# A change to a kernel

A Trainium2 kernel in raw Bass for eight cores. Each change is traced through the code before it is run; then its result is given, and at the end why.

## The inputs

From the reference program:

~~~python
kernel_name = 'mk_conv_preact_d2_conv_nchw512_ab1c07'
_drawn_inputs = setup_inputs
def setup_inputs(seed: int = 0):
    np.random.seed(seed)
    _w = jnp.asarray
    def _rec_inputs():
        import jax
        import jax.numpy as jnp
        _gk = jax.random.key(seed)
        x = -0.0002928 + 1 * jax.random.normal(jax.random.fold_in(_gk, 1), (8, 512, 32, 32), jnp.float32)
        return x
    x = _rec_inputs()
    def _L0_conv_setup():
        import jax, jax.numpy as jnp
        import numpy as np
        DIM = 512
        NUM_HEADS = 8
        KEY_DIM = 64
        VALUE_DIM = 64
        key = jax.random.key(seed)
        k1, k2, k3, k4, k5 = jax.random.split(key, 5)
        s = DIM ** (-0.5)
        x = jax.random.normal(k1, (8, DIM, 32, 32), dtype=jnp.float32)
        query_proj = jax.random.normal(k2, (NUM_HEADS, KEY_DIM, DIM), dtype=jnp.float32) * s
        key_proj = jax.random.normal(k3, (DIM, KEY_DIM), dtype=jnp.float32) * s
        value_proj = jax.random.normal(k4, (DIM, VALUE_DIM), dtype=jnp.float32) * s
        out_proj = jax.random.normal(k5, (DIM, NUM_HEADS, VALUE_DIM), dtype=jnp.float32) * s
        return {'x': x, 'query_proj': query_proj, 'key_proj': key_proj, 'value_proj': value_proj, 'out_proj': out_proj}
    _L0_conv_all = _L0_conv_setup()
    _L0_conv_in = {k: v for k, v in _L0_conv_all.items() if k in ('query_proj', 'key_proj', 'value_proj', 'out_proj', )}
    del _L0_conv_all
    def _L1_conv_setup():
        import jax, jax.numpy as jnp
        import numpy as np
        key = jax.random.key(seed)
        k1, k2, k3, k4, k5 = jax.random.split(key, 5)
        B, Cin, H, W = (64, 512, 28, 28)
        Cout, Rout, Rin, KH, KW = (512, 128, 128, 3, 3)
        scale = 0.05
        return {'x': jax.random.normal(k1, (B, Cin, H, W), dtype=jnp.float32), 'first_factor': jax.random.normal(k2, (Rin, Cin), dtype=jnp.float32) * scale, 'core_tensor': jax.random.normal(k3, (Rout, Rin, KH, KW), dtype=jnp.float32) * scale, 'last_factor': jax.random.normal(k4, (Cout, Rout), dtype=jnp.float32) * scale, 'bias': jax.random.normal(k5, (Cout,), dtype=jnp.float32) * scale}
    _L1_conv_all = _L1_conv_setup()
    _L1_conv_in = {k: v for k, v in _L1_conv_all.items() if k in ('first_factor', 'core_tensor', 'last_factor', 'bias', )}
    del _L1_conv_all
    return {
        "x": x,
        "L0_conv_query_proj": _L0_conv_in["query_proj"],
        "L0_conv_key_proj": _L0_conv_in["key_proj"],
        "L0_conv_value_proj": _L0_conv_in["value_proj"],
        "L0_conv_out_proj": _L0_conv_in["out_proj"],
        "L1_conv_first_factor": _L1_conv_in["first_factor"],
        "L1_conv_core_tensor": _L1_conv_in["core_tensor"],
        "L1_conv_last_factor": _L1_conv_in["last_factor"],
        "L1_conv_bias": _L1_conv_in["bias"],
    }
def setup_inputs(seed=0):
    import zlib
    import numpy as np
    out = dict(_drawn_inputs(seed))
    spreads = {}
    factors = {}
    for name, (base, spread) in spreads.items():
        noise = np.random.default_rng([zlib.crc32(name.encode()), seed]).standard_normal(out[name].shape)
        drawn = base * np.exp(spread * noise) if base else spread * noise
        out[name] = jnp.asarray(drawn.astype(out[name].dtype))
    for name, factor in factors.items():
        out[name] = (out[name] * factor).astype(out[name].dtype)
    return out
~~~

## The kernel

This version passes the check below. Parts that the changes do not touch are left out, as marked.

~~~python
from contextlib import ExitStack
import concourse.bass as bass
from concourse import mybir
F32 = mybir.dt.float32
F32R = mybir.dt.float32r
ALU = mybir.AluOpType
ACT = mybir.ActivationFunctionType
AX = mybir.AxisListType
P = 128
HALF = 512
EPS = 1e-5
def build_program(nc, x, kvq_w, query_w, out_w, first_w, core_w, last_w, bias_w, out):
    _, C, HGT, WID = x.shape
    N = HGT * WID
    CT = C // P
    PAIRS = 1 + query_w.shape[1]
    RANK = last_w.shape[0]
    TAPS = core_w.shape[1] // RANK
    KW = 3
    HALVES = N // HALF
    GROUP = C // 32
    KD = 64
    assert HALVES == 2 and WID == 32 and RANK == P and PAIRS * P == C and TAPS == KW * KW
    UNITS = PAIRS * HALVES
    SUBS = 2 * UNITS
    MT = N // P
# ... lines 27 to 30 left out
    PARTS = 2 * HALVES
    PADW, PADH = WID + 2, HGT + 2
    ROWS = HALF // WID
    BLK = HALF // 2
    BROKEN = SUBS - 2
    QUERIES_AT = {(2 * u - 3, 3): u for u in range(3, UNITS)}
# ... lines 37 to 43 stand in the diff
    FINISHED_LOW_AT = {(15, 0): 0, (15, 1): 1}
    CENTRE_AT, CENTRED_LOW_AT = {(14, 3): 0, (15, 1): 1}, {(15, 0): 0, (15, 2): 1}
    OUT_WEIGHTS_AT = {(2 * p + 6, 0): p for p in range(PAIRS)}
    CORE_WEIGHTS_AT = {(0, 3): 0, (1, 1): 1, (1, 3): 2}
# ... lines 48 to 50 left out
    LAST_WITHIN = {(1, 5): 0, (1, 8): 1, (2, 5): 4, (2, 8): 5}
    LAST_AFTER = [(), (2, 3), range(6, RESULTS)]
    ADDED_BY_POOL = (6, 7)
# ... lines 54 to 60 stand in the diff
        def sb(name, shape, dt=F32):
            return ctx.enter_context(nc.sbuf_tensor(name, shape, dt))
        def sem(name):
            return ctx.enter_context(nc.semaphore(name))
        x1 = sb("x1", [P, CT, N])
        xh, xl = sb("xh", [P, CT, N], F32R), sb("xl", [P, CT, N], F32R)
        qa = sb("qa", [P, 2, 2, HALF], F32R)
        qb = sb("qb", [P, 2, 2, HALF], F32R)
        qs = sb("qs", [P, 2, 2, HALF], F32R)
        ka, kb = sb("ka", [P, N], F32R), sb("kb", [P, N], F32R)
        v1, v2 = sb("v1", [P, MT, P], F32R), sb("v2", [P, MT, P], F32R)
        pf = sb("pf", [P, 2, N])
        ph, pl = sb("ph", [P, 2, N], F32R), sb("pl", [P, 2, N], F32R)
        oth, otl = sb("oth", [P, CT, N], F32R), sb("otl", [P, CT, N], F32R)
        osum = sb("osum", [P, 2, HALF])
        rbc = sb("rbc", [P, 2, HALF])
        onorm = sb("onorm", [P, HALF])
        kvqh, kvql = sb("kvqh", [P, CT, 2 * P], F32R), sb("kvql", [P, CT, 2 * P], F32R)
        wqh, wql = sb("wqh", [P, PAIRS - 1, CT, P], F32R), sb("wql", [P, PAIRS - 1, CT, P], F32R)
        w1h, w1l = sb("w1h", [P, CT, P], F32R), sb("w1l", [P, CT, P], F32R)
        w2h, w2l = sb("w2h", [P, TAPS, P], F32R), sb("w2l", [P, TAPS, P], F32R)
# ... lines 82 to 90 stand in the diff
        nmax = sb("nmax", [P, 2, QT], F32R)
# ... lines 92 to 99 stand in the diff
        last_kept = [pf[:, 0, 0:HALF // 2], pf[:, 0, HALF // 2:HALF]]
        rect_wide = [core_raw[:, i * QT // 2:(i + 1) * QT // 2, :].rearrange("p a b -> p (a b)").rearrange(
            "p (t n) -> p t n", t=QT) for i in range(2)]
        late_centred, onorm_late = wo_raw[:, 0:CT - 1, :], wo_raw[:, PAIRS - 1, :]
# ... lines 104 to 107 left out
        st = ctx.enter_context(nc.psum_tensor("st", [P, 2, 2, HALF], F32))
        ob = ctx.enter_context(nc.psum_tensor("ob", [P, 2, HALF], F32))
        ring = ctx.enter_context(nc.psum_tensor("ring", [P, 2, HALF], F32))
        st_bank = [st[:, 0, 0, :], st[:, 0, 1, :], st[:, 1, 0, :], st[:, 1, 1, :]]
        kv_bank = st_bank[0:2]
        v_bank = ob[:, 0, :].rearrange("p (m n) -> p m n", n=KD)
        first_max_bank = [st_bank[2], st_bank[3], ob[:, 0, :]]
        sums_bank = ob[:, 0, :].rearrange("p (t n) -> p t n", t=QT)
        rec_bank = [ob[0:KD, 0, :], ob[0:KD, 1, :]]
# ... lines 117 to 123 stand in the diff
        class Norm:
            def __init__(self, name, batches):
# ... lines 126 to 142 stand in the diff
                self.centred_done = sem(name + "_centred_done")
                self.low_pool = sem(name + "_low_pool")
                self.w_hi = sem(name + "_w_hi")
# ... lines 146 to 153 stand in the diff
        kv_made, k_hi, k_lo, kb_done, kv_kept = (sem(n) for n in ("kv_made", "k_hi", "k_lo", "kb_done", "kv_kept"))
        v_turned, v_hi, v_lo = sem("v_turned"), sem("v_hi"), sem("v_lo")
        ring_made, max_read = sem("ring_made"), sem("max_read")
        k_lo_pool = sem("k_lo_pool")
# ... lines 158 to 208 left out
        def ring_bank(item):
            if item[:2] == ("max", 0):
                return first_max_bank[item[2] % 3]
            if item == ("queries", 2):
                return ob[:, 1, :]
            return ring[:, place[item] % 2, :]
# ... lines 215 to 220 left out
        def three_pass(pe, bank, hi_lo_pairs, first=True, final=True):
# ... lines 222 to 230 left out
        def late_slot(t, i):
            return t[:, PAIRS - 1, HALF + i * BLK:HALF + (i + 1) * BLK]
# ... lines 233 to 248 left out
        def piece(n):
            return n // HALVES, half(n % HALVES)
# ... lines 251 to 259 left out
        @block.sync
        def _(sp):
# ... lines 262 to 275 stand in the diff
                row = sub_queries(qb, slice(KD, KD + 1), s).bitcast(F32)
                if s < BROKEN:
                    sp.dma_start(row, nmax[:, s % 2, :].bitcast(F32)).then_inc(max_row, 16)
                else:
                    for a in range(2):
                        sp.dma_start(row[:, a, :], nmax[:, s % 2, 2 * a:2 * a + 2].bitcast(F32)).then_inc(max_row, 16)
            def spread_queries_high(u):
                sp.wait_ge(q_hi, u)
                for a in range(2):
                    src = qs[a * 64:a * 64 + 64, u % 2, 0, :].bitcast(F32)
                    sp.dma_start(qa[0:64, u % 2, a, :].bitcast(F32), src).then_inc(q_spread[a], 16)
                    sp.dma_start(qa[64:128, u % 2, a, :].bitcast(F32), src).then_inc(q_spread[a], 16)
            def spread_queries_low(u):
                sp.wait_ge(q_lo, u)
                for a in range(2):
                    sp.dma_start(qb[0:64, u % 2, a, :].bitcast(F32), qs[a * 64:a * 64 + 64, u % 2, 1, :].bitcast(F32)
                                 ).then_inc(ql_spread, 16)
            max_to_row(0)
# ... lines 294 to 299 stand in the diff
                    spread_queries_low(2)
                if (s - 1, 3) in QUERIES_AT:
# ... lines 302 to 305 left out
                if 1 <= s <= BROKEN:
                    r = (s - 1) % 2
                    sp.wait_ge(o_kept, s)
                    sp.dma_start(sumt[:, r, :], osum[64:65, r, :]).then_inc(sums_turned, 16)
                    sp.wait_ge(rec_done, s)
                    sp.dma_start(bounce[r:r + 1, :].rearrange("o (p c) -> (o p) c", c=QT), rect[:, r, :]
                                 ).then_inc(rec_stored, 16)
                    sp.wait_ge(rec_stored, s * 16)
                    if s == 1:
                        sp.wait_ge(v_lo, 1)
                    sp.dma_start(rbc[0:64, r, :], bounce[r:r + 1, :].to_broadcast([64, HALF])
                                 ).then_inc(rec_spread, 16)
            for n, count in STORED_BY_SYNC:
                sp.wait_ge(last_done, ADDED_BY_DVE.index(n + count - 1) + 1)
                store(sp, n, count)
            sp.wait_ge(out_stored, (len(STORED_BY_SYNC) + 1) * 16)
            sp.wait_ge(max_row, max_rows(SUBS))
            for a in range(2):
                sp.wait_ge(q_spread[a], (UNITS - 1) * 32)
            sp.wait_ge(ql_spread, (UNITS - 1) * 32)
        @block.gpsimd
        def _(pool):
            pool.memset(v1[:].bitcast(F32), 1.0).then_inc(ones_ready, 1)
            pool.memset(neg_avg[:], -1.0 / (GROUP * PARTS)).then_inc(consts_ready, 1)
            pool.wait_ge(consts_ready, 1)
            blocks = neg_avg[:].rearrange("p (g j) -> p g j", j=GROUP)
            pool.affine_select(out=blocks, in_=blocks, compare_op=ALU.is_ge, fill=0.0, base=0,
                               pattern=[[-GROUP, P // GROUP], [0, GROUP]], channel_multiplier=1
                               ).then_inc(consts_ready, 1)
            pool.wait_ge(consts_ready, 2)
            pool.affine_select(out=blocks, in_=blocks, compare_op=ALU.is_ge, fill=0.0, base=GROUP - 1,
# ... lines 337 to 353 stand in the diff
                if c > 0:
                    pool.wait_ge(norm.low_pool, c)
                pool.tensor_scalar(dst, x1[:, c, half(1)], norm.neg_mean[:, c:c + 1], 1.0, ALU.add, ALU.mult
                                   ).then_inc(norm.centred_done, 1)
            def centred_low(norm, c, src):
                pool.wait_ge(norm.centred_done, c + 1)
                pool.wait_ge(norm.high_done, 2 * c + 2)
                pool.tensor_tensor(xl[:, c, half(1)], src, xh[:, c, half(1)].bitcast(F32), ALU.subtract
                                   ).then_inc(norm.low_pool, 1)
            def centre_late(c):
                pool.wait_ge(n2.mean_kept, c + 1)
                pool.tensor_scalar(late_centred[:, c, :], x1[:, c, half(1)], n2.neg_mean[:, c:c + 1], 1.0,
                                   ALU.add, ALU.mult).then_inc(n2.centred_done, 1)
            def split(dst_hi, dst_lo, src, hi_done, lo_done, n):
                pool.tensor_scalar(dst_hi, src, 1.0, 0.0, ALU.mult, ALU.add).then_inc(hi_done, 1)
                pool.wait_ge(hi_done, n)
                pool.tensor_tensor(dst_lo, src, dst_hi.bitcast(F32), ALU.subtract).then_inc(lo_done, 1)
            def normalise(t):
# ... lines 372 to 379 left out
                pool.tensor_tensor(onorm[rows, :], osum[0:64, t % 2, :], rbc[0:64, t % 2, :], ALU.mult
# ... lines 381 to 383 left out
            inverse_deviation(n1, 0)
            centred_low(n1, 0, centred)
            centre(n1, 1, centred)
            centred_low(n1, 1, centred)
            inverse_deviation(n1, 1)
# ... lines 389 to 395 stand in the diff
                               ALU.subtract).then_inc(k_lo_pool, 1)
            pool.wait_ge(q_hi, 1)
            pool.wait_ge(q_kept, 1)
            pool.tensor_tensor(qs[:, 1, 1, :], q_full, qs[:, 1, 0, :].bitcast(F32), ALU.subtract).then_inc(q_lo, 1)
            pool.wait_ge(v_hi, 1)
            pool.wait_ge(v_kept, 1)
            pool.tensor_tensor(v2[:, :, 0:KD], v_full, v1[:, :, 0:KD].bitcast(F32), ALU.subtract).then_inc(v_lo, 1)
            for g in range(G):
# ... lines 404 to 408 left out
                cols = slice(HALF, 2 * HALF)
                pool.tensor_tensor(pl[:, g % 2, cols], pf[:, g % 2, cols],
                                   ph[:, g % 2, cols].bitcast(F32), ALU.subtract).then_inc(low_pool, 1)
# ... lines 412 to 414 left out
                if step in CORE_WEIGHTS_AT:
                    n = CORE_WEIGHTS_AT[step]
                    pool.wait_ge(core_loaded, 16)
                    split(w2h[:, 3 * n:3 * n + 3], w2l[:, 3 * n:3 * n + 3], core_raw[:, 3 * n:3 * n + 3],
                          core_hi, core_lo, n + 1)
                if step in OUT_WEIGHTS_AT:
                    p = OUT_WEIGHTS_AT[step]
                    pool.wait_ge(ring_made, made["queries", PAIRS + p])
# ... lines 423 to 426 left out
                if step in GVAR_AT:
                    inverse_deviation(n2, GVAR_AT[step])
                if step in CENTRE_AT:
                    centre_late(CENTRE_AT[step])
                if step in CENTRED_LOW_AT:
                    c = CENTRED_LOW_AT[step]
                    centred_low(n2, c, late_centred[:, c, :])
# ... lines 434 to 438 left out
            inverse_deviation(n2, 2)
            centred_low(n2, 2, late_centred[:, 2, :])
            inverse_deviation(n2, 3)
            for i, n in enumerate(ADDED_BY_POOL):
                _, _, tile, _ = result(n)
                pool.wait_ge(last_copied, i + 1)
                pool.tensor_tensor(tile, last_kept[i], tile, ALU.add).then_inc(last_pool, 1)
        @block.scalar
        def _(act):
            def hi(dst, src, s):
                act.activation(dst, src, ACT.Copy).then_inc(s, 1)
            def centred_high(norm, c, halves=range(HALVES)):
                act.wait_ge(norm.mean_kept, norm.batch_of(c) + 1)
                for j in halves:
                    act.activation(xh[:, c, half(j)], x1[:, c, half(j)], ACT.Identity,
                                   bias=norm.neg_mean[:, c:c + 1]).then_inc(norm.high_done, 1)
            def scaled_high(norm, c, dst, src):
                act.activation(dst, src, ACT.Copy, scale=norm.rstd[:, c:c + 1]).then_inc(norm.w_hi, 1)
            def queries_high(u):
# ... lines 458 to 462 left out
                        act.wait_ge(q_spread[a], (u - 2) * 32)
                hi(tokens(qs[:, u % 2, 0, :]), pixels(ring_bank(item)), q_hi)
# ... lines 465 to 482 stand in the diff
                               ).then_inc(wq_hi, 1)
            act.wait_ge(ring_made, made["queries", 0])
            first_queries_high(0, slice(0, KD))
            for j in range(HALVES):
# ... lines 487 to 492 left out
            for j in range(HALVES):
# ... lines 494 to 498 left out
            hi(tokens(q_full), pixels(ring_bank(("queries", 1))), q_kept)
# ... lines 500 to 503 left out
            def keep_outputs(s):
# ... lines 505 to 507 left out
                hi(osum[:, s % 2, :], ob[:, s % 2, :], o_kept)
            for s in range(SUBS):
                for k in range(STEPS):
                    g = s * STEPS + k
                    if k == 2 and s >= 1:
# ... lines 513 to 519 stand in the diff
                    scores = st[:, g % 2, :, :].rearrange("p a b -> p (a b)")
                    act.activation(pf[:, g % 2, :], scores, ACT.Exp).then_inc(exp_full, 1)
# ... lines 522 to 530 left out
                    if (s, k) in FACTOR_HIGH_AT:
                        c = FACTOR_HIGH_AT[s, k]
                        act.wait_ge(first_loaded, 16)
                        act.wait_ge(n2.rstd_done, c + 1)
                        scaled_high(n2, c, w1h[:, c, :], first_raw[:, c, :])
                    for c, j in PIXELS_HIGH_AT.get((s, k), ()):
                        centred_high(n2, c, (j,))
# ... lines 538 to 542 left out
            for c in range(2, CT):
                centred_high(n2, c)
                act.wait_ge(n2.rstd_done, c + 1)
                scaled_high(n2, c, w1h[:, c, :], first_raw[:, c, :])
            for j in range(HALVES):
# ... lines 548 to 556 left out
            for i, n in enumerate(ADDED_BY_POOL):
                _, c, _, bank = result(n)
                act.wait_ge(last_made, n + 1)
                act.activation(last_kept[i], bank, ACT.Identity, bias=bias_col[:, c:c + 1]).then_inc(last_copied, 1)
            act.wait_ge(last_pool, len(ADDED_BY_POOL))
            store(act, ADDED_BY_POOL[0], len(ADDED_BY_POOL))
        @block.tensor
# ... lines 564 to 581 stand in the diff
                    if item[2] >= 3:
                        pe.wait_ge(max_read, item[2] - 2)
# ... lines 584 to 587 left out
                kind, *rest = ring_items[n - 2]
                if item == ("max", 1, 0):
                    pe.wait_ge(q0_lo, 2)
                elif item == ("max", 1, 1):
                    pe.wait_ge(q_kept, 1)
                elif kind == "queries":
                    pe.wait_ge(q_lo, rest[0])
                elif kind == "max":
                    pe.wait_ge(max_read, 2 * QT * rest[0] + rest[1] + 1)
# ... lines 597 to 603 stand in the diff
                pair, j = unit_at(u)
                mm = three_pass(pe, ring_bank(("queries", u)),
# ... lines 606 to 618 left out
            def max_scores(s, n):
# ... lines 620 to 630 left out
                pe.matmul(ring_bank(item), max_queries(s, t),
                          ka[:, half(j)], start=True, stop=True).then_inc(ring_made, 1)
            def scores(g, i):
# ... lines 634 to 636 left out
                if i == 0 and g == 0:
                    pe.wait_ge(kb_done, HALVES)
                bank = st[:, g % 2, i, :]
# ... lines 640 to 650 left out
            def outputs(g, i):
                s, m = g // STEPS, 2 * (g % STEPS) + i
                bank, cols = ob[:, s % 2, :], half(i)
# ... lines 654 to 659 left out
                pe.matmul(bank, v1[:, m, :], ph[:, g % 2, cols], start=(m == 0), stop=False)
                pe.matmul(bank, v2[:, m, :], ph[:, g % 2, cols], start=False, stop=False)
                pe.wait_ge((low_dve, low_pool)[i], g + 1)
                mm = pe.matmul(bank, v1[:, m, :], pl[:, g % 2, cols], start=False, stop=(m == MT - 1))
                if i == 1:
                    mm.then_inc(av_made, 1)
            def project_out(n, bank, pairs):
                tok = slice(n * P, (n + 1) * P)
                return three_pass(pe, bank, [(oth[:, p, tok], otl[:, p, tok], *query_weights(p))
                                             for p in pairs], pairs[0] == 0, pairs[-1] == PAIRS - 1)
            def first_factor_tile(c):
                pe.wait_ge(n2.w_hi, c + 1)
# ... lines 672 to 685 left out
                            mm.then_inc(y_made, 1)
            def warm_up(times, bank):
# ... lines 688 to 723 stand in the diff
                    if (s, n) == (0, 0):
                        pe.wait_ge(k_lo, 1)
# ... lines 726 to 728 left out
                else:
                    pe.wait_ge(kv_kept, HALVES)
# ... lines 731 to 734 left out
            def late_bank(n):
                return ring_bank(("partial", n)) if n < 6 else st_bank[n - 6]
# ... lines 737 to 750 left out
            for g in range(G + LAG):
# ... lines 752 to 774 left out
                if (s, k) in PROJECT_AT:
                    n = PROJECT_AT[s, k]
                    ring_bank_free(("project", n))
                    pe.wait_ge(o_lo, PAIRS)
                    pe.wait_ge(wo_lo, PAIRS)
                    project_out(n, ring_bank(("project", n)), range(PAIRS)).then_inc(ring_made, 1)
                if (s, k) in PARTIAL_AT:
                    n = PARTIAL_AT[s, k]
                    ring_bank_free(("partial", n))
                    pe.wait_ge(o_lo, PAIRS + 2)
# ... lines 785 to 789 left out
                if (s, k) == (SUBS, 0):
                    pe.wait_ge(o_lo, PAIRS + 3)
# ... lines 792 to 800 left out
            def last_pair(n):
                project_out(n, late_bank(n), range(PAIRS - 1, PAIRS)).then_inc(op_made, 1)
# ... lines 803 to 826 left out
            def last_factor(n):
                p, c, _, bank = result(n)
# ... lines 829 to 837 left out
                pe.matmul(bank, w3h[:, w], zh[:, pixels], start=True, stop=False)
                pe.matmul(bank, w3l[:, w], zh[:, pixels], start=False, stop=False)
                if c == 0:
                    pe.wait_ge(z_lo, p + 1)
                pe.matmul(bank, w3h[:, w], zl[:, pixels], start=False, stop=True).then_inc(last_made, 1)
# ... lines 843 to 846 left out
            pe.wait_ge(core_lo, len(CORE_WEIGHTS_AT))
            for p, (start, length) in enumerate(PIECES):
                bank = z_bank[p][:, 0:length]
                for t in range(TAPS):
                    if p == 0 and t % (2 * KW) == 0:
                        pe.wait_ge(y_hi, t // (2 * KW) + 1)
                    pe.matmul(bank, w2h[:, t, :], tap(t, yh, p), start=(t == 0), stop=False)
                    pe.matmul(bank, w2l[:, t, :], tap(t, yh, p), start=False, stop=False)
                    if (p, t) in LAST_WITHIN:
                        last_factor(LAST_WITHIN[p, t])
                for t in range(TAPS):
                    if p == 0 and t % (2 * KW) == 0:
                        pe.wait_ge(y_lo, t // (2 * KW) + 1)
                    mm = pe.matmul(bank, w2h[:, t, :], tap(t, yl, p), start=False, stop=(t == TAPS - 1))
# ... lines 861 to 864 left out
        def _(dve):
            def lo(dst, full, high, s):
                return dve.tensor_tensor(dst, full, high.bitcast(F32), ALU.subtract).then_inc(s, 1)
            def statistics(norm, n):
# ... lines 869 to 885 stand in the diff
            def variance(norm, b, bank):
                t = norm.batches[b]
                dve.wait_ge(norm.var_made, b + 1)
# ... lines 889 to 897 stand in the diff
                                         xh[:, c, half(j)].bitcast(F32), ALU.add, ALU.subtract
                                         ).then_inc(norm.low_dve, 1)
            def scaled_low(norm, c, dst, src, high):
                dve.wait_ge(norm.rstd_done, norm.batch_of(c) + 1)
                dve.wait_ge(norm.w_hi, c + 1)
                dve.scalar_tensor_tensor(dst, src, norm.rstd[:, c:c + 1], high.bitcast(F32), ALU.mult, ALU.subtract
                                         ).then_inc(norm.w_lo, 1)
            def first_weights_low(c):
                scaled_low(n1, c, kvql[:, c, :], kvq_raw[:, c, :], kvqh[:, c, :])
            def queries_low(u):
# ... lines 908 to 911 left out
                lo(tokens(qs[:, u % 2, 1, :]), pixels(ring_bank(("queries", u))), tokens(qs[:, u % 2, 0, :]), q_lo)
            def first_queries_low(a):
                rows = slice(a * KD, a * KD + KD)
                dve.wait_ge(q0_hi, 2 * a + 1)
                lo(tokens(qb[0:KD, 0, a, :]), pixels(ring_bank(("queries", 0))[rows]), tokens(qa[rows, 0, a, :]), q0_lo)
# ... lines 917 to 920 left out
            def reduce_max(s, n):
# ... lines 922 to 926 left out
                dve.tensor_reduce(nmax2[:, t, j:j + 1], ring_bank(item), AX.X, ALU.max,
                                  negate=True).then_inc(max_read, 1)
            def join_max(s):
# ... lines 930 to 932 left out
                dve.tensor_reduce(nmax[:, s % 2, :], nmax2[:], AX.X, ALU.min).then_inc(max_done, 1)
            def low(g):
# ... lines 935 to 937 left out
                    dve.wait_ge(av_made, g - 1)
                lo(pl[:, g % 2, 0:HALF], pf[:, g % 2, 0:HALF], ph[:, g % 2, 0:HALF], low_dve)
# ... lines 940 to 968 stand in the diff
            dve.wait_ge(q0_hi, 1)
            dve.tensor_copy(qa[KD:P, 0, 0, :], qa[0:KD, 0, 0, :].bitcast(F32)).then_inc(q0_copied, 1)
# ... lines 971 to 979 left out
            def finished_low(c):
                scaled_low(n2, c, w1l[:, c, :], first_raw[:, c, :], w1h[:, c, :])
                centred_low(n2, c)
            def late_reciprocal(i):
# ... lines 984 to 986 left out
                dve.tensor_copy(rect_wide[i], rect[:, i, :].rearrange("p (t n) -> p t n", n=1).to_broadcast([P, QT, KD])
                                ).then_inc(late_rec_wide, 1)
            def late_normalised(i):
                dve.wait_ge(late_rec_spread, i + 1)
                for a in range(2):
                    mm = dve.tensor_tensor(onorm_late[a * KD:(a + 1) * KD, i * BLK:(i + 1) * BLK],
                                           osum[0:KD, i, a * BLK:(a + 1) * BLK], rec_bank[i][:, a * BLK:(a + 1) * BLK],
                                           ALU.mult)
                mm.then_inc(late_norm, 1)
            def late_low(i):
                dve.wait_ge(o_hi, UNITS + i)
                dve.tensor_tensor(late_slot(otl, i), onorm_late[:, i * BLK:(i + 1) * BLK],
                                  late_slot(oth, i).bitcast(F32), ALU.subtract).then_inc(o_lo, 1)
            for s in range(SUBS + 1):
                for k in range(STEPS):
# ... lines 1002 to 1021 left out
                    if (k == 2 and s >= 4 and s % 2 == 0 and s < SUBS) or (s, k) == (SUBS - 1, 3):
                        u = (s - 4) // 2 if s < SUBS - 1 else UNITS - 2
                        dve.wait_ge(o_hi, u + 1)
                        dve.tensor_tensor(unit_slot(otl, u), onorm[:], unit_slot(oth, u).bitcast(F32), ALU.subtract
# ... lines 1026 to 1031 left out
                    if (s, k) in PROJECT_AT:
                        n = PROJECT_AT[s, k]
                        c, cols = piece(n)
                        dve.wait_ge(ring_made, made["project", n])
                        dve.tensor_tensor(x1[:, c, cols], ring_bank(("project", n)), x1[:, c, cols], ALU.add
                                          ).then_inc(x1_done, 1)
                    if (s, k) in STATS_AT:
# ... lines 1039 to 1048 stand in the diff
                        finished_low(FINISHED_LOW_AT[s, k])
            def add_attention(n):
                c, cols = piece(n)
                dve.wait_ge(op_made, n - 3)
                dve.tensor_tensor(x1[:, c, cols], late_banks[n - 4], x1[:, c, cols], ALU.add).then_inc(x1_done, 1)
# ... lines 1054 to 1056 left out
            late_banks = [ring_bank(("partial", 4)), ring_bank(("partial", 5)), st_bank[0], st_bank[1]]
            add_attention(4)
            late_reciprocal(1)
            add_attention(5)
            late_statistics(4)
# ... lines 1062 to 1078 stand in the diff
            scaled_low(n2, 3, w1l[:, 3, :], first_raw[:, 3, :], w1h[:, 3, :])
            for j in range(HALVES):
                dve.wait_ge(y_hi, j + 1)
# ... lines 1082 to 1085 left out
            for n in ADDED_BY_DVE:
                p, c, tile, bank = result(n)
                dve.wait_ge(last_made, n + 1)
                dve.scalar_tensor_tensor(tile, bank, bias_col[:, c:c + 1], tile, ALU.add, ALU.add).then_inc(last_done, 1)
# ... lines 1090 to 1092 left out
def kernel(x, L0_conv_query_proj, L0_conv_key_proj, L0_conv_value_proj, L0_conv_out_proj,
# ... lines 1094 to 1098 left out
    dim = x.shape[1]
    tiles = dim // P
    def rows_to_partitions(w):
        return np.ascontiguousarray(w.reshape(w.shape[0] // P, P, -1).transpose(1, 0, 2))
    query = np.asarray(L0_conv_query_proj).reshape(tiles, P, tiles, P)
    core = np.asarray(L1_conv_core_tensor)
    weights = {
        "kvq_w": rows_to_partitions(np.concatenate([np.asarray(L0_conv_key_proj), np.asarray(L0_conv_value_proj),
# ... lines 1107 to 1109 left out
        "first_w": rows_to_partitions(np.asarray(L1_conv_first_factor).T),
        "core_w": np.ascontiguousarray(core.transpose(1, 2, 3, 0)).reshape(core.shape[1], -1),
# ... lines 1112 to 1123 left out
~~~

## The check

Each version is built for the chip and then run in the instruction-level simulator with its race detector on. The run must end, and the outputs must be finite and agree with the reference within bounds. A version can fail by a data race, a semaphore race, a deadlock, NaN or inf, wrong values, a read of memory that it has not written, or a refusal by the build. The simulator fills memory that was never written with NaN and refuses most reads of bytes that still belong to an earlier tile.

## Change 1, to the kernel above

~~~diff
--- before.py
+++ after.py
@@ -37,7 +37,6 @@
     PROJECT_AT = {(12, 2): 0, (13, 0): 1, (13, 2): 2, (14, 0): 3}
     PARTIAL_AT = {(15, 0): 4, (15, 1): 5}
     STATS_AT = {(12, 3): 0, (13, 1): 1, (13, 3): 2, (14, 1): 3}
-    MSUM_AT = {(13, 1): 0, (14, 1): 1}
     MEAN_AT, SPREAD_AT = {(13, 2): 0, (14, 2): 1}, {(13, 2): 0, (14, 2): 1}
     VAR_AT, GVAR_AT = {(13, 3): 0, (14, 3): 1}, {(13, 3): 0, (14, 3): 1}
     FACTOR_HIGH_AT, PIXELS_HIGH_AT = {(14, 3): 0, (15, 1): 1}, {(14, 3): [(0, 0)], (15, 0): [(0, 1), (1, 0)], (15, 1): [(1, 1)]}
@@ -54,7 +53,7 @@
     STORED_BY_SYNC = [(0, 1), (1, 1), (2, 1), (3, 1), (4, 2), (8, 2), (10, 2)]
     Z_LOW_AFTER = {1: 1, 5: 2}
     ADDED_BY_DVE = [n for n in range(RESULTS) if n not in ADDED_BY_POOL]
-    WARM_BEFORE_MEAN, WARM_BEFORE_VARIANCE, WARM_BEFORE_PRODUCTS = (12, 4), 4, 2
+    WARM_FIRST, WARM_BESIDE_NORM = 13, (2, 3, 2, 2, 3, 2)
     WARM_BEFORE_FIRST_FACTOR = 2
     ctx = ExitStack()
     with ctx:
@@ -82,9 +81,9 @@
         w3h, w3l = sb("w3h", [P, C], F32R), sb("w3l", [P, C], F32R)
         wo_raw = sb("wo_raw", [P, PAIRS, C])
         core_raw = sb("core_raw", [P, TAPS, P])
-        first_raw = sb("first_raw", [P, CT, P])
         ident = sb("ident", [P, P])
-        neg_avg = sb("neg_avg", [P, P])
+        neg_avg, avg_var = sb("neg_avg", [P, P]), sb("avg_var", [P, P])
+        eps_part = sb("eps_part", [P, 2 * PARTS])
         bias_col = sb("bias_col", [P, CT])
         neg_half = sb("neg_half", [P, CT])
         nmax2 = sb("nmax2", [P, QT, 2])
@@ -92,8 +91,11 @@
         sumt, rect = sb("sumt", [P, 2, QT]), sb("rect", [P, 2, QT])
         wq_raw = pf[:].rearrange("p a b -> p (a b)")[:, 0:(PAIRS - 1) * C].rearrange(
             "p (q t n) -> p q t n", q=PAIRS - 1, t=CT)
+        wq_scaled = pf[:].rearrange("p a b -> p (a b)")[:, (PAIRS - 1) * C:(PAIRS - 1) * (C + P)].rearrange(
+            "p (q n) -> p q n", q=PAIRS - 1)
         kvq_raw = rbc[:].rearrange("p a b -> p (a b)").rearrange("p (t n) -> p t n", t=CT)
         last_raw = onorm[:]
+        first_raw = core_raw[:, CT:2 * CT, :]
         v_full, q_full = rbc[:, 0, :].rearrange("p (m n) -> p m n", n=KD), rbc[:, 1, :]
         kv_full = osum[:].rearrange("p a b -> p (a b)")
         centred = osum[:, 0, :]
@@ -117,7 +119,7 @@
         y_bank, z_bank = [ob[:, 0, :], ob[:, 1, :]], [*st_bank[0:2], ring[:, 0, :]]
         last_bank = [st_bank[2], st_bank[3], ob[:, 0, :], ob[:, 1, :]]
         x_loaded = [sem(f"x{c}_loaded") for c in range(CT)]
-        kvq_loaded, wq_loaded = sem("kvq_loaded"), sem("wq_loaded")
+        kvq_loaded, wq_loaded = [sem(f"kvq{h}_loaded") for h in range(2)], sem("wq_loaded")
         last_loaded, core_loaded = sem("last_loaded"), sem("core_loaded")
         first_loaded, wo_loaded, bias_loaded = sem("first_loaded"), sem("wo_loaded"), sem("bias_loaded")
         ones_ready, consts_ready = sem("ones_ready"), sem("consts_ready")
@@ -126,17 +128,14 @@
                 self.batches = [slice(*b) for b in batches]
                 self.stats = sb(name + "_stats", [P, CT, PARTS, 3])
                 self.dmean, self.spread = (sb(name + n, [P, CT, PARTS]) for n in ("_dm", "_sp"))
-                self.msum, self.neg_mean, self.vsum, self.gvar, self.rstd = (
-                    sb(name + n, [P, CT]) for n in ("_ms", "_gm", "_vs", "_gv", "_rs"))
+                self.neg_mean, self.vsum, self.rstd = (sb(name + n, [P, CT]) for n in ("_gm", "_vs", "_rs"))
                 self.stat_done = sem(name + "_stat_done")
-                self.msum_done = sem(name + "_msum_done")
                 self.mean_made = sem(name + "_mean_made")
                 self.mean_kept = sem(name + "_mean_kept")
                 self.dev_done = sem(name + "_dev_done")
                 self.spread_done = sem(name + "_spread_done")
                 self.var_made = sem(name + "_var_made")
                 self.vsum_done = sem(name + "_vsum_done")
-                self.var_kept = sem(name + "_var_kept")
                 self.rstd_done = sem(name + "_rstd_done")
                 self.high_done = sem(name + "_high_done")
                 self.low_dve = sem(name + "_low_dve")
@@ -146,8 +145,9 @@
                 self.w_lo = sem(name + "_w_lo")
             def batch_of(self, c):
                 return next(b for b, t in enumerate(self.batches) if t.start <= c < t.stop)
-        n1, n2 = Norm("n1", [(0, 2), (2, 4)]), Norm("n2", [(0, 1), (1, 2), (2, 3), (3, 4)])
-        wq_hi, wq_lo = sem("wq_hi"), sem("wq_lo")
+        n1, n2 = Norm("n1", [(0, 2), (2, 3), (3, 4)]), Norm("n2", [(0, 1), (1, 2), (2, 3), (3, 4)])
+        avg_ready = sem("avg_ready")
+        wq_hi, wq_lo, wq_full, wq_lo_pool = (sem(n) for n in ("wq_hi", "wq_lo", "wq_full", "wq_lo_pool"))
         wo_hi, wo_lo = sem("wo_hi"), sem("wo_lo")
         core_hi, core_lo = sem("core_hi"), sem("core_lo")
         last_hi, last_lo = sem("last_hi"), sem("last_lo")
@@ -262,14 +262,19 @@
             def load_x(c):
                 sp.dma_start(x1[:, c, :].rearrange("p (o n) -> p o n", o=1),
                              x[0:1, c * P:(c + 1) * P].rearrange("o p h w -> p o (h w)")).then_inc(x_loaded[c], 16)
-            for c in range(CT):
+            def load_weights(h):
+                sp.dma_start(kvq_raw[:, 2 * h:2 * h + 2, :],
+                             kvq_w.rearrange("p (t n) -> p t n", t=CT)[:, 2 * h:2 * h + 2, :] if len(kvq_w.shape) == 2
+                             else kvq_w[:, 2 * h:2 * h + 2, :]).then_inc(kvq_loaded[h], 16)
+            for c in range(CT - 1):
                 load_x(c)
-            sp.dma_start(kvq_raw, kvq_w).then_inc(kvq_loaded, 16)
+            load_weights(0)
+            load_x(CT - 1)
+            load_weights(1)
             sp.dma_start(wq_raw, query_w).then_inc(wq_loaded, 16)
             sp.dma_start(last_raw, last_w).then_inc(last_loaded, 16)
             sp.dma_start(core_raw[:].rearrange("p t n -> p (t n)"), core_w).then_inc(core_loaded, 16)
             sp.dma_start(wo_raw[:], out_w).then_inc(wo_loaded, 16)
-            sp.dma_start(first_raw[:], first_w).then_inc(first_loaded, 16)
             sp.dma_start(bias_col[:], bias_w).then_inc(bias_loaded, 16)
             def max_to_row(s):
                 sp.wait_ge(max_done, s + 1)
@@ -294,6 +299,9 @@
             spread_queries_high(1)
             spread_queries_low(1)
             for s in range(SUBS + 1):
+                if s == 4:
+                    sp.wait_ge(core_lo, len(CORE_WEIGHTS_AT))
+                    sp.dma_start(first_raw, first_w).then_inc(first_loaded, 16)
                 if s == 2:
                     sp.wait_ge(st_made, 2 * STEPS)
                     spread_queries_high(2)
@@ -337,17 +345,18 @@
                                pattern=[[GROUP, P // GROUP], [0, GROUP]], channel_multiplier=-1
                                ).then_inc(consts_ready, 1)
             pool.memset(neg_half[:], -0.5).then_inc(consts_ready, 1)
+            pool.memset(eps_part[:], EPS * N / PARTS).then_inc(consts_ready, 1)
             pool.memset(ident[:], 0.0).then_inc(consts_ready, 1)
-            pool.wait_ge(consts_ready, 5)
+            pool.wait_ge(consts_ready, 6)
             pool.affine_select(out=ident[:], in_=ident[:], compare_op=ALU.not_equal, fill=1.0, base=0,
                                pattern=[[-1, P]], channel_multiplier=1).then_inc(consts_ready, 1)
             pool.memset(v2[:].bitcast(F32), 0.0).then_inc(consts_ready, 1)
             pool.memset(kb[:].bitcast(F32), 1.0).then_inc(consts_ready, 1)
-            pool.wait_ge(consts_ready, 8)
+            pool.wait_ge(consts_ready, 9)
             def inverse_deviation(norm, b):
                 t = norm.batches[b]
-                pool.wait_ge(norm.var_kept, b + 1)
-                pool.tensor_tensor(norm.rstd[:, t], norm.gvar[:, t], neg_half[:, t], ALU.pow
+                pool.wait_ge(norm.vsum_done, b + 1)
+                pool.tensor_tensor(norm.rstd[:, t], norm.vsum[:, t], neg_half[:, t], ALU.pow
                                    ).then_inc(norm.rstd_done, 1)
             def centre(norm, c, dst):
                 pool.wait_ge(norm.mean_kept, norm.batch_of(c) + 1)
@@ -389,7 +398,19 @@
             centre(n1, 2, centred)
             centred_low(n1, 2, centred)
             centre(n1, 3, centred)
+            inverse_deviation(n1, 2)
             centred_low(n1, 3, centred)
+            pool.wait_ge(wq_loaded, 16)
+            for c in range(2, CT):
+                if c > 2:
+                    pool.wait_ge(wq_lo_pool, c - 2)
+                pool.tensor_scalar(wq_scaled, wq_raw[:, :, c, :], n1.rstd[:, c:c + 1], 1.0, ALU.mult, ALU.mult
+                                   ).then_inc(wq_full, 1)
+                pool.wait_ge(wq_full, c - 1)
+                pool.wait_ge(wq_hi, c + 1)
+                pool.tensor_tensor(wql[:, :, c, :], wq_scaled, wqh[:, :, c, :].bitcast(F32), ALU.subtract
+                                   ).then_inc(wq_lo_pool, 1)
+            pool.wait_ge(wq_lo_pool, CT - 2)
             pool.wait_ge(k_hi, 2)
             pool.wait_ge(kv_kept, 1)
             pool.tensor_tensor(ka[KD:P, half(1)], kv_full[0:KD, half(1)], ka[0:KD, half(1)].bitcast(F32),
@@ -465,18 +486,19 @@
             def first_queries_high(a, rows):
                 hi(tokens(qa[rows, 0, a, :]), pixels(ring_bank(("queries", 0))[a * 64:a * 64 + 64]), q0_hi)
             def first_weights_high(c):
-                act.wait_ge(kvq_loaded, 16)
+                act.wait_ge(kvq_loaded[c // 2], 16)
                 act.wait_ge(n1.rstd_done, n1.batch_of(c) + 1)
                 scaled_high(n1, c, kvqh[:, c, :], kvq_raw[:, c, :])
+            act.wait_ge(consts_ready, 3)
+            act.activation(avg_var[:], neg_avg[:], ACT.Copy, scale=-float(PARTS) / N).then_inc(avg_ready, 1)
             centred_high(n1, 0)
             centred_high(n1, 1, (0,))
             first_weights_high(0)
             centred_high(n1, 1, (1,))
             first_weights_high(1)
-            centred_high(n1, 2)
-            centred_high(n1, 3)
-            first_weights_high(2)
-            first_weights_high(3)
+            for c in range(2, CT):
+                centred_high(n1, c)
+                first_weights_high(c)
             act.wait_ge(wq_loaded, 16)
             for c in range(CT):
                 act.activation(wqh[:, :, c, :], wq_raw[:, :, c, :], ACT.Copy, scale=n1.rstd[:, c:c + 1]
@@ -513,7 +535,8 @@
                         keep_outputs(s - 1)
                     act.wait_ge(st_made, g + 1)
                     if g == 0:
-                        act.wait_ge(wq_lo, CT)
+                        act.wait_ge(wq_lo, 2)
+                        act.wait_ge(wq_lo_pool, CT - 2)
                     if g >= 2:
                         act.wait_ge(low_dve, g - 1)
                         act.wait_ge(low_pool, g - 1)
@@ -564,18 +587,20 @@
         def _(pe):
             def group_mean(norm, b, bank):
                 t = norm.batches[b]
-                pe.wait_ge(norm.msum_done, b + 1)
-                pe.matmul(bank[:, 0:t.stop - t.start], neg_avg[:], norm.msum[:, t], start=True, stop=True
+                pe.wait_ge(norm.stat_done, t.stop * HALVES)
+                pe.matmul(bank[:, 0:(t.stop - t.start) * PARTS], neg_avg[:], norm.stats[:, t, :, 1], start=True, stop=True
                           ).then_inc(norm.mean_made, 1)
             def variance_within(norm, b, bank):
                 t = norm.batches[b]
+                cols = bank[:, 0:(t.stop - t.start) * PARTS]
                 pe.wait_ge(norm.stat_done, t.stop * HALVES)
-                pe.matmul(bank[:, 0:(t.stop - t.start) * PARTS], neg_avg[:], norm.stats[:, t, :, 2], start=True, stop=False)
+                pe.matmul(cols, avg_var[:], eps_part[:, 0:(t.stop - t.start) * PARTS], start=True, stop=False)
+                pe.matmul(cols, avg_var[:], norm.stats[:, t, :, 2], start=False, stop=False)
             def group_variance(norm, b, bank):
                 t = norm.batches[b]
                 cols = bank[:, 0:(t.stop - t.start) * PARTS]
                 pe.wait_ge(norm.spread_done, b + 1)
-                pe.matmul(cols, neg_avg[:], norm.spread[:, t, :].rearrange("p c q -> p (c q)"), start=False, stop=True
+                pe.matmul(cols, avg_var[:], norm.spread[:, t, :].rearrange("p c q -> p (c q)"), start=False, stop=True
                           ).then_inc(norm.var_made, 1)
             def ring_bank_free(item):
                 if item[:2] == ("max", 0):
@@ -597,7 +622,7 @@
                 elif kind in ("project", "partial"):
                     pe.wait_ge(x1_done, rest[0] + 1)
                 elif kind == "mean":
-                    pe.wait_ge(n2.dev_done, rest[0] + 1)
+                    pe.wait_ge(n2.mean_kept, rest[0] + 1)
                 else:
                     pe.wait_ge(n2.vsum_done, rest[0] + 1)
             def queries_tile(u, c):
@@ -688,36 +713,52 @@
                 for _ in range(times):
                     pe.matmul(bank, v1[:, 0, :], v1[:, 0:HALF // P, :].rearrange("p m n -> p (m n)"),
                               start=True, stop=True)
+            def first_mean(b):
+                if b > 0:
+                    pe.wait_ge(n1.mean_kept, b)
+                group_mean(n1, b, ob[:, 0, :])
+                if b > 0:
+                    pe.wait_ge(n1.vsum_done, b)
+                variance_within(n1, b, ob[:, 1, :])
+            warm = [lambda times=times: warm_up(times, st_bank[3]) for times in WARM_BESIDE_NORM]
             pe.wait_ge(ones_ready, 1)
-            warm_up(WARM_BEFORE_MEAN[0], st_bank[3])
-            pe.wait_ge(consts_ready, 8)
-            group_mean(n1, 0, ob[:, 0, :])
-            variance_within(n1, 0, ob[:, 1, :])
-            warm_up(WARM_BEFORE_VARIANCE, st_bank[3])
+            warm_up(WARM_FIRST, st_bank[3])
+            pe.wait_ge(consts_ready, 9)
+            pe.wait_ge(avg_ready, 1)
+            pe.wait_ge(n1.stat_done, 3)
+            warm[0]()
+            first_mean(0)
+            warm[1]()
             group_variance(n1, 0, ob[:, 1, :])
-            warm_up(WARM_BEFORE_MEAN[1], st_bank[3])
-            pe.wait_ge(n1.mean_kept, 1)
-            group_mean(n1, 1, ob[:, 0, :])
-            pe.wait_ge(n1.vsum_done, 1)
-            variance_within(n1, 1, ob[:, 1, :])
-            warm_up(WARM_BEFORE_PRODUCTS, st_bank[3])
+            warm[2]()
+            pe.wait_ge(n1.stat_done, 5)
+            warm[3]()
+            first_mean(1)
+            warm[4]()
+            pe.wait_ge(n1.w_hi, 1)
+            warm[5]()
+            group_variance(n1, 1, ob[:, 1, :])
             for c in range(CT):
                 pe.wait_ge(n1.w_lo, c + 1)
                 pe.wait_ge(n1.low_dve, c + 1)
                 if c == CT - 1:
                     queries_tile(0, c)
                 keys_values_tile(0, c)
-                if c == 0:
-                    group_variance(n1, 1, ob[:, 1, :])
                 if c < CT - 1:
                     queries_tile(0, c)
+                if c == 1:
+                    first_mean(2)
                 pe.wait_ge(n1.low_pool, c + 1)
                 keys_values_tile(1, c)
+                if c == 1:
+                    group_variance(n1, 2, ob[:, 1, :])
             for kind, *item in head:
                 if kind == "tile":
                     u, c = item
-                    if u == 1:
+                    if u == 1 and c < 2:
                         pe.wait_ge(wq_lo, c + 1)
+                    elif u == 1:
+                        pe.wait_ge(wq_lo_pool, c - 1)
                     queries_tile(u, c)
                 elif kind == "max":
                     s, n = item
@@ -869,17 +910,16 @@
                 c, j = n // HALVES, n % HALVES
                 dve.bn_stats(norm.stats[:, c, 2 * j:2 * j + 2, :].rearrange("p a b -> p (a b)"),
                              x1[:, c, half(j)]).then_inc(norm.stat_done, 1)
-            def mean_sum(norm, b):
+            def mean_and_spread(norm, b, bank):
                 t = norm.batches[b]
-                dve.wait_ge(norm.stat_done, t.stop * HALVES)
-                dve.tensor_reduce(norm.msum[:, t], norm.stats[:, t, :, 1], AX.X, ALU.add).then_inc(norm.msum_done, 1)
-            def spreads(norm, b, bank):
-                t = norm.batches[b]
+                n = t.stop - t.start
                 dve.wait_ge(norm.mean_made, b + 1)
-                dve.tensor_copy(norm.neg_mean[:, t], bank[:, 0:t.stop - t.start]).then_inc(norm.mean_kept, 1)
+                dve.tensor_reduce(norm.neg_mean[:, t], bank[:, 0:n * PARTS].rearrange("p (c q) -> p c q", q=PARTS),
+                                  AX.X, ALU.add).then_inc(norm.mean_kept, 1)
+                dve.wait_ge(norm.mean_kept, b + 1)
                 dve.tensor_tensor(norm.dmean[:, t, :], norm.stats[:, t, :, 1],
-                                  bank[:, 0:t.stop - t.start].rearrange("p (c q) -> p c q", q=1).to_broadcast(
-                                      [P, t.stop - t.start, PARTS]), ALU.add).then_inc(norm.dev_done, 1)
+                                  norm.neg_mean[:, t].rearrange("p (c q) -> p c q", q=1).to_broadcast([P, n, PARTS]),
+                                  ALU.add).then_inc(norm.dev_done, 1)
                 dve.wait_ge(norm.dev_done, b + 1)
                 dve.scalar_tensor_tensor(norm.spread[:, t, :], norm.dmean[:, t, :], float(N // PARTS),
                                          norm.dmean[:, t, :], ALU.mult, ALU.mult).then_inc(norm.spread_done, 1)
@@ -889,9 +929,6 @@
                 dve.tensor_reduce(norm.vsum[:, t],
                                   bank[:, 0:(t.stop - t.start) * PARTS].rearrange("p (c q) -> p c q", q=PARTS),
                                   AX.X, ALU.add).then_inc(norm.vsum_done, 1)
-                dve.wait_ge(norm.vsum_done, b + 1)
-                dve.tensor_scalar(norm.gvar[:, t], norm.vsum[:, t], -float(PARTS) / N, EPS, ALU.mult, ALU.add
-                                  ).then_inc(norm.var_kept, 1)
             def centred_low(norm, c, j=0):
                 dve.wait_ge(norm.high_done, 2 * c + j + 1)
                 dve.scalar_tensor_tensor(xl[:, c, half(j)], x1[:, c, half(j)], norm.neg_mean[:, c:c + 1],
@@ -940,29 +977,30 @@
             def half_statistics(c, j):
                 dve.wait_ge(x_loaded[c], 16)
                 statistics(n1, HALVES * c + j)
-            def tile_statistics(c):
-                for j in range(HALVES):
-                    half_statistics(c, j)
-            tile_statistics(0)
-            tile_statistics(1)
-            mean_sum(n1, 0)
-            tile_statistics(2)
-            spreads(n1, 0, ob[:, 0, :])
+            def first_low(c):
+                centred_low(n1, c)
+                first_weights_low(c)
+            mean_bank, var_bank = ob[:, 0, :], ob[:, 1, :]
+            for c in range(2):
+                half_statistics(c, 0)
+                half_statistics(c, 1)
+            mean_and_spread(n1, 0, mean_bank)
+            half_statistics(2, 0)
+            variance(n1, 0, var_bank)
+            half_statistics(2, 1)
+            centred_low(n1, 0)
+            mean_and_spread(n1, 1, mean_bank)
+            first_weights_low(0)
             half_statistics(3, 0)
-            variance(n1, 0, ob[:, 1, :])
+            variance(n1, 1, var_bank)
+            first_low(1)
             half_statistics(3, 1)
-            mean_sum(n1, 1)
-            centred_low(n1, 0)
-            first_weights_low(0)
-            spreads(n1, 1, ob[:, 0, :])
-            centred_low(n1, 1)
-            variance(n1, 1, ob[:, 1, :])
-            first_weights_low(1)
             centred_low(n1, 2)
-            centred_low(n1, 3)
+            mean_and_spread(n1, 2, mean_bank)
             first_weights_low(2)
-            first_weights_low(3)
-            for c in range(CT):
+            variance(n1, 2, var_bank)
+            first_low(3)
+            for c in range(2):
                 dve.wait_ge(wq_hi, c + 1)
                 dve.scalar_tensor_tensor(wql[:, :, c, :], wq_raw[:, :, c, :], n1.rstd[:, c:c + 1],
                                          wqh[:, :, c, :].bitcast(F32), ALU.mult, ALU.subtract).then_inc(wq_lo, 1)
@@ -1039,10 +1077,8 @@
                         n = STATS_AT[s, k]
                         dve.wait_ge(x1_done, n + 1)
                         statistics(n2, n)
-                    if (s, k) in MSUM_AT:
-                        mean_sum(n2, MSUM_AT[s, k])
                     if (s, k) in SPREAD_AT:
-                        spreads(n2, SPREAD_AT[s, k], ring_bank(("mean", SPREAD_AT[s, k])))
+                        mean_and_spread(n2, SPREAD_AT[s, k], ring_bank(("mean", SPREAD_AT[s, k])))
                     if (s, k) in GVAR_AT:
                         variance(n2, GVAR_AT[s, k], ring_bank(("var", GVAR_AT[s, k])))
                     if (s, k) in FINISHED_LOW_AT:
@@ -1062,17 +1098,15 @@
             late_normalised(1)
             late_statistics(5)
             late_low(1)
-            mean_sum(n2, 2)
-            spreads(n2, 2, st_bank[2])
+            mean_and_spread(n2, 2, st_bank[2])
             add_attention(6)
             late_statistics(6)
             variance(n2, 2, st_bank[3])
             centred_low(n2, 2)
             add_attention(7)
             late_statistics(7)
-            mean_sum(n2, 3)
             scaled_low(n2, 2, w1l[:, 2, :], first_raw[:, 2, :], w1h[:, 2, :])
-            spreads(n2, 3, ring[:, 0, :])
+            mean_and_spread(n2, 3, ring[:, 0, :])
             variance(n2, 3, ring[:, 1, :])
             centred_low(n2, 3)
             centred_low(n2, 3, 1)
~~~

### Trace

1. The diff, in order.
 - `MSUM_AT` goes; the warm-up constants change.
 - `first_raw` moves from its own buffer to `core_raw[:, 4:8, :]`. `avg_var` and `eps_part` [P,8] are new, and `wq_scaled` is a view of `pf`.
 - `kvq_loaded` becomes two semaphores. `msum`, `gvar`, `msum_done` and `var_kept` go. n1 gets batches (0,2),(2,3),(3,4). `avg_ready`, `wq_full` and `wq_lo_pool` are new.
 - SP loads kvq in halves, and first_w at s == 4.
 - Pool: constants counted to 9, `pow` on `vsum`, and the low query weights of c = 2, 3.
 - ACT: `avg_var`, and a new order of weights. The g == 0 wait changes.
 - PE: the mean comes straight from stats, eps is a matmul, and the head is reordered.
 - DVE: `mean_and_spread`, and a new order of the norm work.

2. Does `first_raw` collide in `core_raw`? There are TAPS = 9 rows and CT = 4, so it takes rows 4..7. `rect_wide` takes rows 0:2 and 2:4 (QT = 4), which is disjoint. The old core bytes are read by Pool's `split`. SP does `sp.wait_ge(core_lo, len(CORE_WEIGHTS_AT))` = 3, and each low follows a wait on its high, so all core reads are over. Pool reaches the third split at step (1,3), which needs nothing from SP at s = 4. ACT waits `first_loaded` 16, and DVE reads after `w_hi`. Closed.

3. kvq halves. The host array is [128, 4, 256], so the else branch slices tiles 2h:2h+2. ACT waits `kvq_loaded[c // 2]`; DVE follows through `w_hi` c+1. The covered tiles match.

4. Constants. Increments: memset neg_avg 1, two selects 2 and 3, neg_half 4, eps_part 5, ident 6, ident select 7, v2 8, kb 9. The waits of 6 and 9 match. ACT waits 3 before reading `neg_avg`. Could a later memset supply the third count? Each Q7 core takes instructions in queue order, and an instruction completes once all eight cores are done (the Trainium skill, "GPSIMD Engine Reference"), so the memset behind cannot complete before the select. PE waits 9 and `avg_ready` 1.

5. Arithmetic. GROUP = 16, PARTS = 4, N = 1024. Each mean column is minus the sum of 16 part means over 64; DVE adds four columns, giving the negated mean. `avg_var` = (-1/64)(-4/1024) = 1/16384. Four columns of M2 plus 256·dmean² over 16 channels give the variance. Eps per column: 16 · (eps·256) / 16384 = eps/4, and four columns give eps. `eps_part` has 8 columns, and the widest batch needs 8. `vsum` therefore equals the old `gvar`.

6. PSUM flags. `variance_within` opens ob bank 1 with start=True on eps; the next two matmuls there use start=False. Does a start=True land in between? The means go to ob bank 0, warm-ups to `st_bank[3]`, keys and values to `st_bank[0:2]`, and queries 0 to ring. Queries 2 in ob bank 1 comes after the loop. The Trainium skill ("PSUM — Partial Sum Buffer") limits the clearing to the bank written, so the partial sums survive.

7. Bank reuse. DVE now reads the mean bank only in the reduce that increments `mean_kept`; `dmean` reads `neg_mean` after `dve.wait_ge(norm.mean_kept, b + 1)`. PE waits `mean_kept` b before group_mean b, and `vsum_done` b before variance_within b. The ring clause for "mean" changes to `mean_kept`, which is enough as `dmean` no longer reads the bank. Stats are read by DVE after `mean_made`, which PE raised after `stat_done`.

8. Deadlock, first trip. DVE raises stat_done to 4; PE makes mean 0; DVE mean_kept 1, spread 1, stat 5; PE group_variance 0; DVE vsum 1, then stat 6. centred_low(0) needs high_done 1, and ACT has mean_kept 1. PE first_mean(1) needs stat 6, mean_kept 1 and vsum 1: all present. DVE first_weights_low(0) needs rstd 1 and w_hi 1; Pool's first inverse needs vsum 1 only. PE then needs w_hi 1 and spread 2, which DVE gave before first_weights_low(0).

9. Middle trip. DVE: stat 7, variance 1 (var_made 2), first_low(1) with high_done 3 and w_hi 2, stat 8. PE at c = 0 needs w_lo 1, low_dve 1 and low_pool 1. At c = 1 it needs w_lo 2 and low_dve 2, then first_mean(2) needs mean_kept 2, stat 8 and vsum 2. centred_low(2) needs high_done 5, and ACT needs mean_kept 2 for that. DVE mean_and_spread(2) gets mean_made 3.

10. Last trip. DVE first_weights_low(2) needs rstd 2 and w_hi 3. Pool reaches inverse 1 after low_pool 2, which needs high_done 4. PE waits low_pool 2, then group_variance 2 with spread 3. DVE vsum 3. Pool centre 3 needs mean_kept 3, and inverse 2 needs vsum 3. ACT centred_high(3) needs mean_kept 3, and its weights need rstd 3. DVE first_low(3) follows. No cycle; w_lo and low_dve both rise in order 0,1,2,3.

11. `wq_scaled` takes pf columns 1536..1919 of 2048, beyond `wq_raw`'s 1536. At c = 3 the overwrite waits `wq_lo_pool` 1. The subtract waits `wq_full` 1, 2 and `wq_hi` 3, 4. The Exp into pf at g = 0 waits `wq_lo` 2 and `wq_lo_pool` 2, so both readers are done.

12. Does Pool read its own `rstd` with no ordering? It never waits `rstd_done` there, and consecutive Pool instructions are no barrier. Column 2: Pool's centred_low(n1, 3) waited high_done 8; ACT raised 7 and 8 after first_weights_high(2), which waited rstd_done 2. Column 3: in the c = 2 trip Pool waited `wq_hi` 3, and ACT gets there only after first_weights_high(3) waited rstd_done 3. Both ordered, indirectly.

13. PE uses low query weights: c < 2 on `wq_lo` c+1, c ≥ 2 on `wq_lo_pool` 1 and 2. Pool's production depends only on ACT's `wqh` loop, which precedes ACT's wait for ring results. Pool's later wait on `k_hi` comes after.

14. n2. group_mean waits stat_done 2, 4, 6, 8. Stats 0,1 fall at (12,3),(13,1), before SPREAD (13,2); late statistics 5 precedes mean_and_spread(2), and 7 precedes (3). PE's late lines are left out; the called functions keep their interface. SBUF shrinks: 2 KiB of `first_raw` goes, about 544 bytes come.

15. No fault remains. The riskiest new access is Pool reading `n1.rstd[:, 3:4]`, closed by `pool.wait_ge(wq_hi, c + 1)` at c = 2 behind ACT's `rstd_done` wait. The forecast is a pass; the residual risk is in unprinted lines.

Verdict before the run: it passes the check (chance of passing: 87 in 100).

### Result

The version passed the check.

## Why change 1 passed

A near version failed with a data race:

~~~text
RaceCondition: Serialization hazard (Pool instruction with Q7 core 4 writing SBUF partitions 64-79 then Pool instruction with Q7 core 0 writing SBUF partitions 64-79): the earlier instruction is Pool instruction #30 and engine Pool is only synchronized with Pool instructions through #29 when the current instruction issues; two Q7 cores both reading, or both writing, the same 16 SBUF partitions at the same time can corrupt data and hang the Pool engine (seen on trn2 hardware). Make the Pool engine wait for the earlier instruction's completion before it issues the current one.
Earlier instruction:
[cut]
~~~

From that version to this one:

~~~diff
--- before.py
+++ after.py
@@ -411,4 +411,5 @@
                 pool.tensor_tensor(wql[:, :, c, :], wq_scaled, wqh[:, :, c, :].bitcast(F32), ALU.subtract
                                    ).then_inc(wq_lo_pool, 1)
+            pool.wait_ge(wq_lo_pool, CT - 2)
             pool.wait_ge(k_hi, 2)
             pool.wait_ge(kv_kept, 1)
~~~

The added Pool block ends with `pool.tensor_tensor(wql[:, :, c, :], ...)`, whose operands cover all 128 partitions from 0, so Q7 core 4 writes partitions 64-79. The next Pool compute instruction writes `ka[KD:P, half(1)]`, which starts at partition 64. Cores are counted from the operand's start, so core 0 writes 64-79.

Before the change the neighbour in front was `centred_low(n1, 3, centred)`. PE waits `n1.low_pool` 4 before the last `keys_values_tile(1, c)`, on whose result `k_hi` 2 most likely rests (those ACT lines are left out). That ordered the pair indirectly. Nothing in that chain waits for the new `wql` subtract, so `k_hi` and `kv_kept` do not cover it.

`pool.wait_ge(wq_lo_pool, CT - 2)` waits for 2, which only the c = 3 subtract completes. The near version lacks that line alone. Its message says Pool is synchronized through #29 and blames #30: likely the c = 3 `tensor_scalar`, covered by `pool.wait_ge(wq_full, c - 1)`, and the c = 3 subtract.

The rule, two cores never writing the same 16 partitions at once, comes from the message; the Trainium skill ("GPSIMD Engine Reference") adds that consecutive Pool instructions are no barrier.

On a chip. No chip run of this version is shown, and a pass in the simulator leaves that open.

The trace in hindsight. The forecast was right, but the trace never tested the place that most easily breaks. Steps 8 to 10 on deadlock, 11 on `wq_scaled` and 12 on `rstd` hold on recount.
Step 15 is false: "The riskiest new access is Pool reading `n1.rstd[:, 3:4]`". The near run shows that the riskiest pair is the `wql` write from partition 0 followed by the `ka` write from partition 64, closed by `pool.wait_ge(wq_lo_pool, CT - 2)`.
Step 12 named the missing barrier between Pool instructions but applied it only to `rstd`; step 13 passed the pair with "Pool's later wait on `k_hi` comes after".
Step 14 rested on left-out PE lines; the result settles it for the simulator.

To carry over. When Pool work is inserted before a Pool instruction whose operand starts at another partition, map the cores from each operand's start and find the wait that covers the newly inserted last instruction; a wait that covered the former neighbour need not cover it.
